# A change to a kernel

A Trainium2 kernel in raw Bass. Each change is traced through the code before it is run; then its result is given, and at the end why.

## The inputs

From the reference program:

~~~python
kernel_name = 'mk_adaln_d1_jaxref_r8_4a8789'
_drawn_inputs = setup_inputs
def setup_inputs(seed: int=0):
    np.random.seed(seed)
    _w = jnp.asarray
    def _L0_attn_setup():
        import jax, jax.numpy as jnp
        import numpy as np
        N_HEAD = 16
        key = jax.random.key(seed)
        k1, k2, k3 = jax.random.split(key, 3)
        B, T, C = (4, 256, 256)
        x = jax.random.normal(k1, (B, T, C), dtype=jnp.float32)
        w_attn = jax.random.normal(k2, (C, 3 * C), dtype=jnp.float32) * (1.0 / np.sqrt(C))
        b_attn = jnp.zeros((3 * C,), dtype=jnp.float32)
        w_proj = jax.random.normal(k3, (C, C), dtype=jnp.float32) * (1.0 / np.sqrt(C))
        b_proj = jnp.zeros((C,), dtype=jnp.float32)
        return {'x': x, 'w_attn': w_attn, 'b_attn': b_attn, 'w_proj': w_proj, 'b_proj': b_proj}
    _L0_attn_in = _L0_attn_setup()
    def _L0_ffn_setup():
        import jax, jax.numpy as jnp
        import numpy as np
        GROUP_SIZE = 64
        def ternary_quant(w_fp32, g=GROUP_SIZE):
            w = w_fp32.astype(jnp.bfloat16)
            w_g = w.reshape(-1, g)
            scale = jnp.clip(jnp.mean(jnp.abs(w_g), axis=-1, keepdims=True), 1e-08, None)
            q = jnp.clip(jnp.round(w_g / scale), -1, 1)
            w_hat = (q * scale).reshape(w.shape)
            return w + jax.lax.stop_gradient(w_hat - w)
        def rms_norm(x):
            eps = jnp.finfo(x.dtype).eps.astype(jnp.float32)
            xf = x.astype(jnp.float32)
            inv = jax.lax.rsqrt(jnp.mean(xf * xf, axis=-1, keepdims=True) + eps)
            return (xf * inv).astype(x.dtype)
        key = jax.random.key(seed)
        k1, k2, k3 = jax.random.split(key, 3)
        B, S, D = (2, 256, 256)
        H = 4 * D
        x = jax.random.normal(k1, (B, S, D), dtype=jnp.float32).astype(jnp.bfloat16)
        w_gate_up = jax.random.normal(k2, (2 * H, D), dtype=jnp.float32) * 0.02
        w_proj = jax.random.normal(k3, (D, H), dtype=jnp.float32) * 0.02
        return {'x': x, 'w_gate_up': w_gate_up, 'w_proj': w_proj}
    _L0_ffn_in = _L0_ffn_setup()
    _L0_c = _w((lambda *s: np.random.randn(*s).astype(np.float32) * 0.05)(4, 256))
    _L0_wmod = _w((lambda *s: np.random.randn(*s).astype(np.float32) * 0.05)(256, 6 * 256) * 256 ** (-0.5))
    _d = {'L0_attn_x': _L0_attn_in['x'], 'L0_attn_w_attn': _L0_attn_in['w_attn'], 'L0_attn_b_attn': _L0_attn_in['b_attn'], 'L0_attn_w_proj': _L0_attn_in['w_proj'], 'L0_attn_b_proj': _L0_attn_in['b_proj'], 'L0_ffn_w_gate_up': _L0_ffn_in['w_gate_up'], 'L0_ffn_w_proj': _L0_ffn_in['w_proj'], 'L0_c': _L0_c, 'L0_wmod': _L0_wmod}
    _x0 = _d['L0_attn_x']
    _d['L0_attn_x'] = jax.random.normal(jax.random.fold_in(jax.random.key(seed), 1), (4, 256, 256), dtype=_x0.dtype)
    del _x0
    return _d
def setup_inputs(seed=0):
    import zlib
    import numpy as np
    out = dict(_drawn_inputs(seed))
    spreads = {'L0_attn_b_attn': (0.0, 0.293), 'L0_attn_b_proj': (0.0, 0.303)}
    factors = {}
    for name, (base, spread) in spreads.items():
        noise = np.random.default_rng([zlib.crc32(name.encode()), seed]).standard_normal(out[name].shape)
        drawn = base * np.exp(spread * noise) if base else spread * noise
        out[name] = jnp.asarray(drawn.astype(out[name].dtype))
    for name, factor in factors.items():
        out[name] = (out[name] * factor).astype(out[name].dtype)
    return out
~~~

## The kernel

This version passes the check below. Parts that the changes do not touch are left out, as marked.

~~~python
from contextlib import ExitStack
import concourse.bass as bass
from concourse import mybir
F32 = mybir.dt.float32
F32R = mybir.dt.float32r
BF16 = mybir.dt.bfloat16
U16 = mybir.dt.uint16
ALU = mybir.AluOpType
ACT = mybir.ActivationFunctionType
AX = mybir.AxisListType
P = 128
BANK = 512
H = 16
# ... lines 14 to 19 left out
NU = H // 2
NRING = 3
NX = 2
QCH = 3
def plan(B, HT):
# ... lines 25 to 50 stand in the diff
        steps += [gu[0], ("pv", i, 1)]
        if ok(i + 2):
            steps.append(("v", i + 2))
        steps.append(gu[1])
        if ok(i + 1):
# ... lines 56 to 62 stand in the diff
    steps += [("gu", B - 1, u) for u in range(HT // 2)] + [("down", B - 1), ("ss", B - 1)]
    return [s for s in steps if s]
def number(steps, kinds):
    return {s: n for n, s in enumerate(s for s in steps if s[0] in kinds)}
def adaln_block(nc, x, w_attn, b_attn, w_proj, b_proj, w_gate_up, w_down, c, wmod, out):
    B, T, C = x.shape
    D = C // H
    CT = C // P
    QB = T // P
    HID = w_down.shape[1]
    HT = HID // P
    GT = 2 * HT
    GU = HT // 2
# ... lines 76 to 78 left out
    KX = KS + SHIFT_PARTS
    NQ = GT * C + CT * HID
    QW = NQ // QCH
# ... lines 82 to 89 stand in the diff
            return ctx.enter_context(nc.sbuf_tensor(name, shape, dt))
        def sem(name):
            return ctx.enter_context(nc.semaphore(name))
        xs = sb("xs", [P, B, QB, C])
        c_sb = sb("c_sb", [B, C])
        wat = sb("wat", [P, CT, 3 * C])
        wpr = sb("wpr", [P, CT, C])
        bqk_rows = sb("bqk_rows", [2, C])
        bqk_by_channel = sb("bqk_by_channel", [2, C])
        bqk = sb("bqk", [P, CT, 2])
        bv = sb("bv", [P, C])
        bpr = sb("bpr", [P, C])
        wguT = sb("wguT", [P, CT, 2 * HID], F32R)
        wdnT = sb("wdnT", [P, HT, C], F32R)
# ... lines 104 to 108 left out
        ident = sb("ident", [P, P])
        ident16 = sb("ident16", [P, P], BF16)
        maskq = sb("maskq", [P, 2, P], BF16)
# ... lines 112 to 118 stand in the diff
        gate = sb("gate", [P, B, 2, C])
        bnst = sb("bnst", [P, QB, 6])
        stat = sb("stat", [P, QB, 2])
# ... lines 122 to 125 left out
        qk32 = sb("qk32", [P, 2 * CT, T])
        qkp = sb("qkp", [P, 3, 2 * CT, T], BF16)
# ... lines 128 to 137 left out
        x1 = [sb(f"x1_{i}", [P, QB, C]) for i in range(2)]
# ... lines 139 to 143 left out
        with ExitStack() as start:
# ... lines 145 to 151 left out
            grow = early("grow", [B, 3, 2 * C])
        probs = sb("probs", [P, NU, UW])
        hb = sb("hb", [P, HT, T])
        hsq = sb("hsq", [P, HT, T])
        hp = sb("hp", [P, 2, HT, T], F32R)
        h2p = sb("h2p", [P, 2, CT, T], F32R)
        qst.append(sb("qst1", [KX, H, T], BF16))
# ... lines 159 to 166 stand in the diff
        const_zero, const_ready, vz_zero, ones_ready = (
            sem(n) for n in ("const_zero", "const_ready", "vz_zero", "ones_ready"))
        ring_full, bank_full = sem("ring_full"), sem("bank_full")
        ring_free = [sem(f"ring_free{i}") for i in range(NRING)]
        bank_free = [sem(f"bank_free{i}") for i in range(NX)]
        csil_ready, grow_ready = sem("csil_ready"), sem("grow_ready")
        wb_ready, wmask_ready, wsign_ready, wmag_ready, what_ready, wq_ready = (
# ... lines 174 to 182 stand in the diff
            sem(n) for n in ("silu_ready", "hhi_ready", "hlo_ready", "sq_ready", "rinv_ready",
                             "out_ready", "out_sent"))
        def ring(*step):
            return U[RING[step] % NRING]
        def bank(*step):
            return X[BANKS[step] % NX]
        def frees(*step):
            if step in RING:
                return ring_free[RING[step] % NRING]
            return bank_free[BANKS[step] % NX]
        def filled(eng, *step):
            if step in RING:
                eng.wait_ge(ring_full, RING[step] + 1)
            else:
                eng.wait_ge(bank_full, BANKS[step] + 1)
        def read(eng, *step):
            if step in RING:
                eng.wait_ge(frees(*step), RING[step] // NRING + 1)
            else:
                eng.wait_ge(frees(*step), BANKS[step] // NX + 1)
# ... lines 203 to 223 stand in the diff
                sp.wait_ge(parts_out, 16 * 3 * (b + 1))
# ... lines 225 to 239 stand in the diff
                for i in range(SHIFT_PARTS):
                    sp.dma_start(qst[b % 2][KS + i:KS + i + 1, :, :], mparts[:, i, :]).then_inc(shift_in, 16)
# ... lines 242 to 250 stand in the diff
                    write_parts(i + 2)
                if i >= 2:
                    send_out(i - 2)
# ... lines 254 to 256 left out
                    send_shift(i + 1)
            for b in range(B - 2, B):
                send_out(b)
# ... lines 260 to 266 stand in the diff
            for m in (ident, ident16):
                nc.gpsimd.affine_select(out=m[:, :], in_=m[:, :], compare_op=ALU.not_equal, fill=1.0, base=0,
                                        pattern=[[-1, P]], channel_multiplier=1).then_inc(const_ready, 1)
            nc.gpsimd.affine_select(out=maskq[:, :, :], in_=maskq[:, :, :], compare_op=ALU.is_ge, fill=MASKED, base=0,
# ... lines 271 to 291 stand in the diff
                pool.wait_ge(pool_step, b + 1)
                for q in range(QB):
                    nc.gpsimd.tensor_tensor(xr[:, q, :], xs[:, b, q, :], gbp[:, :], ALU.add).then_inc(xr_ready, 1)
            def scaled(i):
                mask = wmask[:, i * QW:(i + 1) * QW].rearrange("p (g n) -> p g n", n=GROUP)
                pool.wait_ge(wmask_ready, i + 1)
                nc.gpsimd.tensor_tensor(mask, mask, wscale[:, i * QG:(i + 1) * QG].unsqueeze(2).to_broadcast([P, QG, GROUP]),
                                        ALU.mult).then_inc(wmag_ready, 1)
            def hidden_low(b, u):
                n = GU * b + u
                pool.wait_ge(hhi_ready, n + 1)
                nc.gpsimd.tensor_tensor(hp[:, 1, 2 * u:2 * u + 2, :], hb[:, 2 * u:2 * u + 2, :],
                                        hp[:, 0, 2 * u:2 * u + 2, :].bitcast(F32), ALU.subtract).then_inc(hlo_ready, 1)
            def less_weights(i):
                cols = slice(i * QW, (i + 1) * QW)
                pool.wait_ge(what_ready, i + 1)
                nc.gpsimd.tensor_tensor(wmask[:, cols], wmask[:, cols], wb[:, cols], ALU.subtract)\
                    .then_inc(wmin_ready, 1)
            def square_sum(b, u):
                n = GU * b + u
                pool.wait_ge(sq_ready, n + 1)
                if u >= 2:
                    pool.wait_ge(sum_ready, GU * b + u - 1)
                if u >= 1:
                    nc.gpsimd.tensor_tensor(hsq[:, 0:2, :], hsq[:, 0:2, :], hsq[:, 2 * u:2 * u + 2, :],
                                            ALU.add).then_inc(sum_ready, 1)
                if u == GU - 1:
                    pool.wait_ge(sum_ready, GU * b + u)
                    nc.gpsimd.tensor_tensor(hsq[:, 0, :], hsq[:, 0, :], hsq[:, 1, :], ALU.add).then_inc(sum_ready, 1)
# ... lines 321 to 325 left out
            def rsqrt2(b):
                rsqrt(xn2_var, b + 1, rstd, vareps, rstd2_ready)
# ... lines 328 to 334 left out
            pool.wait_ge(rstd_ready, 2)
            pool.wait_ge(vz_zero, 2)
            nc.gpsimd.memset(kst[1][KS:KX, :, :], 1.0).then_inc(ones_ready, 1)
            pool.wait_ge(ones_ready, 2)
# ... lines 339 to 346 stand in the diff
                    rsqrt1(i + 3)
                residual(i)
                if i == 0:
# ... lines 350 to 383 stand in the diff
                nc.scalar.activation(dst.rearrange("p (d h) -> p d h", h=H), src.rearrange("p (h d) -> p d h", d=D),
                                     ACT.Copy).then_inc(done, 1)
            act.wait_ge(bqk_in, 16)
            by_channel(bqk_by_channel[:, :], bqk_rows[:, :], bqk_ordered)
            act.wait_ge(wqk_in, 16)
# ... lines 389 to 398 left out
            def modulated1(b):
                if b == 0:
                    read(act, "modc", 0)
                else:
                    filled(act, "v", b - 1)
                modulated("trA", b, 2, 0, (hT,))
            def modulated2(b):
# ... lines 406 to 408 left out
                modulated("tr2", b, 6, 4, (h2, h2p[:, 0, :, :]))
            def qk(b):
                filled(act, "qk", b)
# ... lines 412 to 428 stand in the diff
                    filled(act, "pv", b - 1, u // (NU // CT))
                nc.scalar.activation(probs[:, u, :], ring("st", b, u)[:, :, :].rearrange("p a n -> p (a n)")[:, 0:UW],
                                     ACT.Exp, scale=SCALE).then_inc(frees("st", b, u), 1)
# ... lines 432 to 448 left out
            def weight_signs(i):
                cols = slice(i * QW, (i + 1) * QW)
                act.wait_ge(wb_ready, i + 1)
                nc.scalar.activation(wsign[:, cols], wb[:, cols], ACT.Sign).then_inc(wsign_ready, 1)
            def weights(n):
# ... lines 454 to 458 left out
                else:
                    dst = wdnT[:, 2 * (n - 8):2 * (n - 8) + 2, :]
                    src = src.rearrange("p (a n) -> p a n", n=C)
                nc.scalar.activation(dst, src, ACT.Copy).then_inc(frees("wT", n), 1)
            modulated1(0)
            qk(0)
            modulated1(1)
# ... lines 466 to 485 stand in the diff
                        weights(2 * u - 1)
# ... lines 487 to 492 stand in the diff
                        silu(i - 1, u)
                        hidden_high(i - 1, u - 1)
                    hidden_high(i - 1, GU - 1)
# ... lines 496 to 505 left out
        def _(dve):
            steps = [0]
            def link(*instructions):
                for ins in instructions:
# ... lines 510 to 519 stand in the diff
                                            ALU.subtract, ALU.mult).then_inc(done, 1)
            def csil_columns():
                filled(dve, "modT")
                nc.vector.tensor_copy(bqk[:, :, :], bank("modT")[:, CT * B:CT * B + 2 * CT].rearrange("p (t s) -> p t s", s=2))
                nc.vector.tensor_copy(csT[:, :, :], bank("modT")[:, 0:CT * B].rearrange("p (t b) -> p t b", b=B))\
                    .then_inc(frees("modT"), 1)
# ... lines 526 to 531 left out
            def gates():
                filled(dve, "grow")
                raw = bank("grow")[0:B, :]
                sgn, mag, res = grow[:, 0, :], grow[:, 1, :], grow[:, 2, :]
                link(nc.vector.tensor_scalar(sgn, raw, 0.0, 2.0, ALU.is_ge, ALU.mult))
                nc.vector.scalar_tensor_tensor(mag, sgn, -1.0, raw, ALU.add, ALU.mult).then_inc(frees("grow"), 1)
                read(dve, "grow")
                link(nc.vector.tensor_scalar_max(mag, mag, 0.25))
                nc.vector.scalar_tensor_tensor(res, sgn, -1.0, mag, ALU.add, ALU.mult).then_inc(grow_ready, 1)
# ... lines 541 to 551 left out
            def threshold(i):
                mag = wmask[:, i * QW:(i + 1) * QW].rearrange("p (g n) -> p g n", n=GROUP)
                thr = wthr[:, i * QG:(i + 1) * QG]
                nc.vector.tensor_tensor(mag, mag, thr.unsqueeze(2).to_broadcast([P, QG, GROUP]),
                                        ALU.is_gt).then_inc(wmask_ready, 1)
            def signed(i):
                w = wmask[:, i * QW:(i + 1) * QW]
                dve.wait_ge(wsign_ready, i + 1)
                dve.wait_ge(wmag_ready, i + 1)
                nc.vector.tensor_tensor(w, w, wsign[:, i * QW:(i + 1) * QW], ALU.mult).then_inc(what_ready, 1)
            def plus_weights(i):
                w = wmask[:, i * QW:(i + 1) * QW]
                dve.wait_ge(wmin_ready, i + 1)
                nc.vector.tensor_tensor(w, w, wb[:, i * QW:(i + 1) * QW], ALU.add).then_inc(wq_ready, 1)
            def layernorm1(b):
                dve.wait_ge(x_in[b], 16)
                if b >= 1:
# ... lines 569 to 579 stand in the diff
                    filled(dve, "pv", b - 2, CT - 1)
                for kb in range(QB):
                    dst = vz[b % 2][:, kb, :, :].rearrange("p (j a) n -> p j (a n)", a=2)
                    src = bank("v", b)[:, kb * C:(kb + 1) * C].rearrange("p (j a n) -> p j a n", a=2, n=D)
                    bias = bv[:, :].rearrange("p (j a n) -> p j a n", a=2, n=D)
                    for a in range(2):
                        last = nc.vector.tensor_tensor(dst[:, :, 48 * a:48 * a + D], src[:, :, a, :], bias[:, :, a, :],
                                                       ALU.add)
# ... lines 588 to 603 stand in the diff
                    filled(dve, "maxT", b - 1)
                r = ring("m", b, u)
                nc.vector.tensor_reduce(nmax[:, 1, 2 * u:2 * u + 2], r[:, 0, :].rearrange("p (h n) -> p h n", n=T),
                                        axis=AX.X, op=ALU.max, negate=True)
                nc.vector.tensor_reduce(nmax[:, 0, 2 * u:2 * u + 2], r[:, 1, 0:2 * P].rearrange("p (h n) -> p h n", n=P),
                                        axis=AX.X, op=ALU.max, negate=True).then_inc(frees("m", b, u), 1)
            def shifts(b):
# ... lines 611 to 615 left out
                dve.wait_ge(shift_ready, b + 1)
                nc.vector.tensor_tensor(mparts[:, 1, :], m, mparts[:, 0, :], ALU.subtract).then_inc(frees("maxT", b), 1)
            def y(b, t):
                filled(dve, "pv", b, t)
                if b >= 1 and t == 0:
                    filled(dve, "wo", b - 1)
                link(nc.vector.reciprocal(rden[:, :], bank("pv", b, t)[:, T:2 * T]))
                nc.vector.tensor_tensor(yT[:, t, :], bank("pv", b, t)[:, 0:T], rden[:, :], ALU.mult)\
# ... lines 624 to 629 stand in the diff
                last.then_inc(frees("wo", b), 1)
# ... lines 631 to 644 stand in the diff
                    dve.wait_ge(sq_ready, GU * (b - 1) + u + 1)
                    dve.wait_ge(hlo_ready, GU * (b - 1) + u + 1)
                nc.vector.tensor_tensor(hb[:, 2 * u:2 * u + 2, :].rearrange("p a n -> p (a n)"), sg[:, u % 2, :],
                                        ring("gu", b, u)[:, 1, :], ALU.mult).then_inc(frees("gu", b, u), 1)
            def mean_square(b):
                filled(dve, "ss", b)
                nc.vector.tensor_scalar(ms[:, :], bank("ss", b)[:, 0:QB], 1.0 / HID, RMS_EPS, ALU.mult, ALU.add)\
                    .then_inc(frees("ss", b), 1)
            def output(b):
                filled(dve, "down", b)
                dve.wait_ge(rinv_ready, b + 1)
                last = [nc.vector.scalar_tensor_tensor(att[:, q, :], bank("down", b)[:, q * C:(q + 1) * C],
                                                       rinv[:, q:q + 1], gate[:, b, 1, :], ALU.mult, ALU.mult)
                        for q in range(QB)][-1]
                last.then_inc(frees("down", b), 1)
                read(dve, "down", b)
                if b >= 1:
                    dve.wait_ge(out_sent, 16 * b)
                nc.vector.tensor_tensor(ob[:, :, :], att[:, :, :], x1[b % 2][:, :, :], ALU.add).then_inc(out_ready, 1)
# ... lines 664 to 673 left out
            for n in range(3):
                part(1, n)
            values(1)
# ... lines 677 to 698 stand in the diff
                        signed(0)
# ... lines 700 to 720 stand in the diff
                    hidden(i - 1, 1)
# ... lines 722 to 748 stand in the diff
                    nc.tensor.transpose(bank("modT")[:, t * B:(t + 1) * B], c_sb[:, t * P:(t + 1) * P], ident[0:B, 0:B])
                for t in range(CT):
                    last = nc.tensor.transpose(bank("modT")[:, CT * B + 2 * t:CT * B + 2 * t + 2], bqk_by_channel[:, t * P:(t + 1) * P],
                                               ident[0:2, 0:2])
                return last
            def mod_columns(n):
# ... lines 755 to 759 left out
                for j in range(2):
                    for t in range(CT):
                        o = bank("modc", n)[:, (CT * j + t) * B:(CT * j + t + 1) * B]
                        for k in range(CT):
                            first = (3 * n + j) * C + t * P
                            last = mm(o, wmod_sb[:, k, first:first + P], csT[:, k, :], start=(k == 0), stop=(k == CT - 1))
                return last
            def gate_rows():
                pe.wait_ge(gates_in, 16)
                for n, j in enumerate((2, 5)):
                    for k in range(CT):
# ... lines 771 to 779 stand in the diff
                    for q in range(QB):
                        last = nc.tensor.transpose(bank(step, b)[:, t * T + q * P:t * T + (q + 1) * P],
                                                   xn[:, q, t * P:(t + 1) * P], ident[:, :])
# ... lines 783 to 793 left out
            def v(b):
                if b == 0:
                    pe.wait_ge(wv_in, 16)
                for q in range(QB):
                    for k in range(CT):
                        last = mm(bank("v", b)[:, q * C:(q + 1) * C], hT[:, k, q * P:(q + 1) * P], wat[:, k, 2 * C:3 * C],
                                  start=(k == 0), stop=(k == CT - 1))
# ... lines 801 to 807 stand in the diff
                mm(r[:, 0, :].rearrange("p (a n) -> p a n", n=T)[:, :, P:T], ident16[:, :], maskq[:, :, :],
                   start=False, stop=True)
                for a in range(2):
# ... lines 811 to 817 left out
                    last = nc.tensor.transpose(bank("maxT", b)[0:H, q * P:(q + 1) * P], nmax[:, q, :], ident[:, :])
# ... lines 819 to 861 left out
            def gate_up(b, u):
# ... lines 863 to 866 left out
                for g in range(2):
                    for i in range(2):
                        col = g * HID + (2 * u + i) * P
                        for n in range(2 * CT):
                            last = mm(ring("gu", b, u)[:, g, i * T:(i + 1) * T], wguT[:, n % CT, col:col + P],
                                      h2p[:, n // CT, n % CT, :], start=(n == 0), stop=(n == 2 * CT - 1))
                return last
            def down(b):
# ... lines 875 to 892 stand in the diff
                    if n < 8:
                        g, t = divmod(n, CT)
                        src = (4 * g + i) * C + t * P
                        pe.wait_ge(wq_ready, 1 if g < 2 else 2)
                    else:
                        src = GT * C + (i % 2) * HID + (2 * (n - 8) + i // 2) * P
                        pe.wait_ge(wq_ready, QCH)
# ... lines 900 to 906 stand in the diff
            for step in STEPS:
                if step in RING:
                    if RING[step] >= NRING:
                        pe.wait_ge(ring_free[RING[step] % NRING], RING[step] // NRING)
                    run[step[0]](*step[1:]).then_inc(ring_full, 1)
# ... lines 912 to 917 left out
def kernel(**inputs):
# ... lines 919 to 924 left out
    for name in INS:
        a = np.ascontiguousarray(inputs[name])
        arrays[f"in_{name}"] = a
        args.append(nc.dram_tensor(f"in_{name}", a.shape, mb.dt.from_np(a.dtype), kind="ExternalInput").ap())
    shape = arrays["in_L0_attn_x"].shape
    args.append(nc.dram_tensor("out_x", shape, mb.dt.float32, kind="ExternalOutput").ap())
# ... lines 931 to 933 left out
~~~

## The check

Each version is built for the chip and then run in the instruction-level simulator with its race detector on. The run must end, and the outputs must be finite and agree with the reference within bounds. A version can fail by a data race, a semaphore race, a deadlock, NaN or inf, wrong values, a read of memory that it has not written, or a refusal by the build. The simulator fills memory that was never written with NaN and refuses most reads of bytes that still belong to an earlier tile. The race detector takes semaphore waits and drains, with what follows from them, as order. Queue order serves between TensorE's matmuls and transposes, except in the row-tile case below; on another engine it does not order a compute instruction's write after an earlier compute instruction's read, whatever the distance. It also counts as data races, when nothing orders them, two engines on one PSUM bank and 32-partition quadrant, reads included; two matmuls from different row tiles of one tiling mode into one bank and quadrant; and two Pool instructions in which different Q7 cores both read or both write the same 16 partitions, the cores being counted from each operand's start partition. A wait on an engine's compute instruction covers its earlier compute instructions. Most reads of SBUF or PSUM bytes last written under another tensor's name are refused, padding included.

## Change 1, to the kernel above

~~~diff
--- before.py
+++ after.py
@@ -25,26 +25,21 @@
     ok = lambda b: 0 <= b < B
     steps = [("modT",), ("trA", 0), ("modc", 0), ("qk", 0), ("v", 0), ("trA", 1), ("qk", 1), ("grow",), ("modc", 1),
              ("v", 1)]
-    for u in range(NU):
-        steps.append(("m", 0, u))
-        if u < B:
-            steps.append(("gate", u))
-    steps += [("maxT", 0), ("trA", 2), ("qk", 2)]
+    steps += [("m", 0, u) for u in range(NU)] + [("maxT", 0), ("trA", 2), ("qk", 2)]
     for i in range(B):
-        if i >= 1 and ok(i + 2):
-            steps.append(("trA", i + 2))
+        last = i == B - 1
         for u in range(NU):
             steps.append(("st", i, u))
             if ok(i + 1):
                 steps.append(("m", i + 1, u))
             if u == 0 and i >= 1 and ok(i + 2):
                 steps.append(("qk", i + 2))
-            if u == 1 and ok(i - 1):
-                steps.append(("tr2", i - 1))
             if u == 2 and ok(i - 2):
                 steps += [("down", i - 2), ("ss", i - 2)]
-            if u == 5:
+            if u == 5 - last:
                 steps.append(("pv", i, 0))
+            if u == 1 + 3 * last and ok(i - 1):
+                steps.append(("tr2", i - 1))
             if u in (3, 4) and i == 1:
                 steps += [("wT", 2 * u - 2), ("wT", 2 * u - 1)]
         gu = [("gu", i - 1, u) for u in range(HT // 2)] if i >= 1 else [None] * 4
@@ -56,7 +51,10 @@
             steps.append(("maxT", i + 1))
         if i == 0:
             steps += [("wT", n) for n in range(4)]
-        steps += [("wo", i), gu[2], gu[3]]
+        steps.append(("wo", i))
+        if ok(i + 3):
+            steps.append(("trA", i + 3))
+        steps += [gu[2], gu[3]]
         if i == 1:
             steps += [("wT", n) for n in range(8, 12)]
     steps += [("down", B - 2), ("ss", B - 2), ("tr2", B - 1)]
@@ -82,8 +80,9 @@
     QG = QW // GROUP
     STEPS = plan(B, HT)
     RING = number(STEPS, ("qk", "st", "m", "gu"))
-    BANKS = number(STEPS, ("modT", "modc", "grow", "gate", "trA", "v", "pv", "wo", "down", "ss", "tr2", "maxT", "wT"))
+    BANKS = number(STEPS, ("modT", "modc", "grow", "trA", "v", "pv", "wo", "down", "ss", "tr2", "maxT", "wT"))
     scratch = nc.dram_tensor("qk_parts", (2, 3, 2, C, T), BF16, kind="Internal").ap()
+    gate_scratch = nc.dram_tensor("gates", (B, 2 * C), F32, kind="Internal").ap()
     ctx = ExitStack()
     with ctx:
         def sb(name, shape, dt=F32):
@@ -112,7 +111,6 @@
         maskk = sb("maskk", [P, 2, P], BF16)
         onesz = sb("onesz", [P, 2, 32])
         onescol = sb("onescol", [P, 1])
-        pick = sb("pick", [B, B, P])
         expo = sb("expo", [P, QB])
         csT = sb("csT", [P, CT, B])
         modc = sb("modc", [P, 8, B])
@@ -159,8 +157,9 @@
         U = [ctx.enter_context(nc.psum_tensor(f"U{i}", [P, 2, BANK], F32)) for i in range(NRING)]
         X = [ctx.enter_context(nc.psum_tensor(f"X{i}", [P, BANK], F32)) for i in range(NX)]
         x_in = [sem(f"x_in{b}") for b in range(B)]
-        c_in, wmod_in, bqk_in, wqk_in, wv_in, wpr_in, bias_in = (
-            sem(n) for n in ("c_in", "wmod_in", "bqk_in", "wqk_in", "wv_in", "wpr_in", "bias_in"))
+        c_in, wmod_in, bqk_in, wqk_in, wv_in, wpr_in, bv_in, bpr_in, gates_out, gate_in = (
+            sem(n) for n in ("c_in", "wmod_in", "bqk_in", "wqk_in", "wv_in", "wpr_in", "bv_in", "bpr_in",
+                             "gates_out", "gate_in"))
         bqk_ordered, wqk_ordered = sem("bqk_ordered"), sem("wqk_ordered")
         gates_in = sem("gates_in")
         wraw_in = [sem(f"wraw_in{i}") for i in range(QCH)]
@@ -174,9 +173,10 @@
             sem(n) for n in ("wb_ready", "wmask_ready", "wsign_ready", "wmag_ready", "what_ready", "wq_ready"))
         dve_step, pool_step = sem("dve_step"), sem("pool_step")
         var_ready, rstd_ready, xn_ready = sem("var_ready"), sem("rstd_ready"), sem("xn_ready")
+        stack_in = [sem(f"stack_in{i}") for i in range(2)]
         qkhi_ready, wmin_ready, sum_ready = sem("qkhi_ready"), sem("wmin_ready"), sem("sum_ready")
-        part_ready, parts_out, stack_in, shift_ready, shift_in = (
-            sem(n) for n in ("part_ready", "parts_out", "stack_in", "shift_ready", "shift_in"))
+        part_ready, parts_out, shift_ready, shift_in = (
+            sem(n) for n in ("part_ready", "parts_out", "shift_ready", "shift_in"))
         xn2_var, rstd2_ready, xr_ready, x1_ready, xn2_ready, h2lo_ready = (
             sem(n) for n in ("xn2_var", "rstd2_ready", "xr_ready", "x1_ready", "xn2_ready", "h2lo_ready"))
         silu_ready, hhi_ready, hlo_ready, sq_ready, rinv_ready, out_ready, out_sent = (
@@ -203,21 +203,30 @@
         block = ctx.enter_context(nc.Block())
         @block.sync
         def _(sp):
-            sp.dma_start(xs[:, 0, :, :], x[0].rearrange("(q p) c -> p q c", p=P)).then_inc(x_in[0], 16)
+            def load_x(b):
+                sp.dma_start(xs[:, b, :, :], x[b].rearrange("(q p) c -> p q c", p=P)).then_inc(x_in[b], 16)
+            def load_ternary(i):
+                src = (w_gate_up[i * QW // C * P:(i + 1) * QW // C * P, :] if i < QCH - 1 else w_down)
+                sp.dma_start(wraw[:, i * QW:(i + 1) * QW].rearrange("p (t n) -> p t n", n=C if i < QCH - 1 else HID),
+                             src.rearrange("(t p) n -> p t n", p=P)).then_inc(wraw_in[i], 16)
             wa = w_attn.rearrange("(t p) n -> p t n", p=P)
+            load_x(0)
             sp.dma_start(wqk_raw[:, :, :], wa[:, :, 0:2 * C]).then_inc(wqk_in, 16)
-            sp.dma_start(xs[:, 1, :, :], x[1].rearrange("(q p) c -> p q c", p=P)).then_inc(x_in[1], 16)
+            load_x(1)
             sp.dma_start(wat[:, :, 2 * C:3 * C], wa[:, :, 2 * C:3 * C]).then_inc(wv_in, 16)
-            for b in range(2, B):
-                sp.dma_start(xs[:, b, :, :], x[b].rearrange("(q p) c -> p q c", p=P)).then_inc(x_in[b], 16)
+            sp.dma_start(bv[:, :], b_attn[2 * C:3 * C].unsqueeze(0).to_broadcast([P, C])).then_inc(bv_in, 16)
+            load_x(2)
+            sp.dma_start(wmod_sb[:, :, 2 * C:6 * C],
+                         wmod.rearrange("(t p) n -> p t n", p=P)[:, :, 2 * C:6 * C]).then_inc(gates_in, 16)
+            load_ternary(0)
             def write_parts(b):
                 if b >= 2:
-                    sp.wait_ge(stack_in, 16 * 6 * (b - 1))
+                    sp.wait_ge(stack_in[b % 2], 16 * 6 * (b // 2))
                 for i in range(3):
                     if i == 0:
-                        sp.wait_ge(qkhi_ready, b + 1)
+                        sp.wait_ge(qkhi_ready, 2 * CT * (b + 1))
                     else:
-                        sp.wait_ge(part_ready, 3 * b + 1 + i)
+                        sp.wait_ge(part_ready, 6 * b + 4 + i)
                     sp.dma_start(scratch[b % 2, i].rearrange("s (t p) n -> p (s t) n", p=P),
                                  qkp[:, i, :, :]).then_inc(parts_out, 16)
             def read_parts(b):
@@ -225,15 +234,15 @@
                 if b >= 2:
                     filled(sp, "st", b - 2, NU - 1)
                 if b == 1:
-                    filled(sp, "gate", B - 1)
+                    filled(sp, "modc", 1)
                 row = 0
                 for n, top in ((3, 0), (2, 1), (1, 2)):
                     rows = slice(row, row + n * D)
                     sp.dma_start(qst[b % 2][rows, :, :],
-                                 scratch[b % 2, 0:n, 0].rearrange("i (d h) n -> i d (h n)", h=H)).then_inc(stack_in, 16)
+                                 scratch[b % 2, 0:n, 0].rearrange("i (d h) n -> i d (h n)", h=H)).then_inc(stack_in[b % 2], 16)
                     sp.dma_start(kst[b % 2][rows, :, :],
                                  scratch[b % 2, top:top + 1, 1].rearrange("i (d h) n -> i d (h n)", h=H)
-                                 .to_broadcast([n, D, H * T])).then_inc(stack_in, 16)
+                                 .to_broadcast([n, D, H * T])).then_inc(stack_in[b % 2], 16)
                     row += n * D
             def send_shift(b):
                 read(sp, "maxT", b)
@@ -242,9 +251,20 @@
             def send_out(b):
                 sp.wait_ge(out_ready, b + 1)
                 sp.dma_start(out[b].rearrange("(q p) c -> p q c", p=P), ob[:, :, :]).then_inc(out_sent, 16)
-            for b in range(2):
-                write_parts(b)
-                read_parts(b)
+            write_parts(0)
+            read_parts(0)
+            for i in range(1, QCH):
+                load_ternary(i)
+            load_x(3)
+            sp.wait_ge(grow_ready, 1)
+            sp.dma_start(gate_scratch[:, :], grow[:, 2, :]).then_inc(gates_out, 16)
+            write_parts(1)
+            sp.wait_ge(gates_out, 16)
+            sp.dma_start(gate[:, :, :, :].rearrange("p b a n -> p (b a n)"),
+                         gate_scratch.rearrange("b n -> (b n)").unsqueeze(0).to_broadcast([P, 2 * B * C])).then_inc(gate_in, 16)
+            read_parts(1)
+            sp.dma_start(bpr[:, :], b_proj.unsqueeze(0).to_broadcast([P, C])).then_inc(bpr_in, 16)
+            sp.dma_start(wpr[:, :, :], w_proj.rearrange("(t p) n -> p t n", p=P)).then_inc(wpr_in, 16)
             send_shift(0)
             for i in range(B):
                 if i + 2 < B:
@@ -260,7 +280,7 @@
             sp.wait_ge(out_sent, 16 * B)
         @block.gpsimd
         def _(pool):
-            zeros = (ident, ident16, maskq, maskk, onesz, pick)
+            zeros = (ident, ident16, maskq, maskk, onesz)
             for m in zeros:
                 nc.gpsimd.memset(m[:], 0.0).then_inc(const_zero, 1)
             pool.wait_ge(const_zero, len(zeros))
@@ -271,21 +291,18 @@
                                     pattern=[[0, 2], [-1, P]], channel_multiplier=1).then_inc(const_ready, 1)
             nc.gpsimd.affine_select(out=maskk[:, :, :], in_=maskk[:, :, :], compare_op=ALU.is_ge, fill=MASKED, base=0,
                                     pattern=[[0, 2], [1, P]], channel_multiplier=-1).then_inc(const_ready, 1)
-            nc.gpsimd.affine_select(out=pick[:, :, :], in_=pick[:, :, :], compare_op=ALU.not_equal, fill=1.0, base=0,
-                                    pattern=[[-1, B], [0, P]], channel_multiplier=1).then_inc(const_ready, 1)
             for a in range(2):
                 nc.gpsimd.memset(onesz[:, a, D * a:D * a + D], 1.0).then_inc(const_ready, 1)
             nc.gpsimd.memset(onescol[:, :], 1.0).then_inc(const_ready, 1)
             nc.gpsimd.memset(expo[:, :], -0.5).then_inc(const_ready, 1)
-            pool.wait_ge(const_ready, 9)
+            pool.wait_ge(const_ready, 8)
             def rsqrt(ready, count, out_, in_, done):
                 pool.wait_ge(ready, count)
                 nc.gpsimd.tensor_tensor(out_[:, :], in_[:, :], expo[:, :], ALU.pow).then_inc(done, 1)
             def residual(b):
                 if b == 0:
-                    pool.wait_ge(bias_in, 32)
-                    read(pool, "gate", B - 1)
-                    read(pool, "gate", B - 2)
+                    pool.wait_ge(bpr_in, 16)
+                    pool.wait_ge(gate_in, 16)
                 if b >= 1:
                     pool.wait_ge(x1_ready, b)
                 nc.gpsimd.tensor_tensor(gbp[:, :], gate[:, b, 0, :], bpr[:, :], ALU.mult).then_inc(pool_step, 1)
@@ -339,8 +356,9 @@
             rsqrt1(2)
             scaled(0)
             for i in range(B):
-                if i >= 1:
-                    rsqrt2(i - 1)
+                if i == 1:
+                    scaled(2)
+                    less_weights(1)
                 if i >= 2:
                     inverse_rms(i - 2)
                 if i + 3 < B:
@@ -350,34 +368,26 @@
                     less_weights(0)
                     scaled(1)
                 if i == 1:
-                    less_weights(1)
-                    scaled(2)
                     less_weights(2)
                 if i >= 1:
-                    for u in range(GU):
+                    for u in range(GU // 2):
                         hidden_low(i - 1, u)
                         square_sum(i - 1, u)
-            rsqrt2(B - 1)
+                rsqrt2(i)
+                if i >= 1:
+                    for u in range(GU // 2, GU):
+                        hidden_low(i - 1, u)
+                        square_sum(i - 1, u)
             inverse_rms(B - 2)
-            for u in range(GU):
-                hidden_low(B - 1, u)
+            for u in range(GU - 1):
                 square_sum(B - 1, u)
             inverse_rms(B - 1)
         @block.scalar
         def _(act):
             act.dma_start(c_sb[:, :], c).then_inc(c_in, 16)
             act.dma_start(bqk_rows[:, :], b_attn[0:2 * C].rearrange("(s n) -> s n", s=2)).then_inc(bqk_in, 16)
-            wm = wmod.rearrange("(t p) n -> p t n", p=P)
-            act.dma_start(wmod_sb[:, :, 0:2 * C], wm[:, :, 0:2 * C]).then_inc(wmod_in, 16)
-            act.dma_start(wmod_sb[:, :, 2 * C:6 * C], wm[:, :, 2 * C:6 * C]).then_inc(gates_in, 16)
-            act.dma_start(bv[:, :], b_attn[2 * C:3 * C].unsqueeze(0).to_broadcast([P, C])).then_inc(bias_in, 16)
-            act.dma_start(bpr[:, :], b_proj.unsqueeze(0).to_broadcast([P, C])).then_inc(bias_in, 16)
-            for i in range(QCH):
-                src = (w_gate_up[i * QW // C * P:(i + 1) * QW // C * P, :].rearrange("(t p) n -> p t n", p=P)
-                       if i < QCH - 1 else w_down.rearrange("(t p) n -> p t n", p=P))
-                act.dma_start(wraw[:, i * QW:(i + 1) * QW].rearrange("p (t n) -> p t n", n=C if i < QCH - 1 else HID),
-                              src).then_inc(wraw_in[i], 16)
-            act.dma_start(wpr[:, :, :], w_proj.rearrange("(t p) n -> p t n", p=P)).then_inc(wpr_in, 16)
+            act.dma_start(wmod_sb[:, :, 0:2 * C],
+                          wmod.rearrange("(t p) n -> p t n", p=P)[:, :, 0:2 * C]).then_inc(wmod_in, 16)
             act.wait_ge(c_in, 16)
             nc.scalar.activation(c_sb[:, :], c_sb[:, :], ACT.Silu).then_inc(csil_ready, 1)
             def by_channel(dst, src, done):
@@ -412,17 +422,11 @@
                 if b == 0:
                     read(act, "modT")
                 if b >= 1:
-                    act.wait_ge(part_ready, 3 * b)
+                    act.wait_ge(part_ready, 6 * b)
                     act.wait_ge(parts_out, 16 * 3 * b)
-                for o, done in ((qkp[:, 0, :, :], qkhi_ready), (qk32, frees("qk", b))):
-                    for t in range(2 * CT):
-                        last = nc.scalar.activation(o[:, t, :], ring("qk", b)[:, t // CT, (t % CT) * T:(t % CT + 1) * T],
-                                                    ACT.Identity, bias=bqk[:, t % CT, t // CT:t // CT + 1])
-                    last.then_inc(done, 1)
-            def gates(b):
-                filled(act, "gate", b)
-                nc.scalar.activation(gate[:, b, :, :].rearrange("p a n -> p (a n)"), bank("gate", b)[:, :],
-                                     ACT.Copy).then_inc(frees("gate", b), 1)
+                for t in range(2 * CT):
+                    nc.scalar.activation(qkp[:, 0, t, :], ring("qk", b)[:, t // CT, (t % CT) * T:(t % CT + 1) * T],
+                                         ACT.Identity, bias=bqk[:, t % CT, t // CT:t // CT + 1]).then_inc(qkhi_ready, 1)
             def probabilities(b, u):
                 filled(act, "st", b, u)
                 if b >= 1:
@@ -466,20 +470,17 @@
             qk(1)
             for i in range(QCH):
                 cast_weights(i)
-            for b in range(B):
-                gates(b)
-            for i in range(QCH):
-                weight_signs(i)
+            weight_signs(0)
             modulated1(2)
             qk(2)
+            for i in range(1, QCH):
+                weight_signs(i)
             for i in range(B):
-                if i >= 1 and i + 2 < B:
-                    modulated1(i + 2)
                 for u in range(NU):
                     probabilities(i, u)
                     if u == 0 and i >= 1 and i + 2 < B:
                         qk(i + 2)
-                    if u == 1 and i >= 1:
+                    if u == 1 + 3 * (i == B - 1) and i >= 1:
                         modulated2(i - 1)
                     if u in (3, 4) and i == 1:
                         weights(2 * u - 2)
@@ -487,6 +488,8 @@
                 if i == 0:
                     for n in range(4):
                         weights(n)
+                if i + 3 < B:
+                    modulated1(i + 3)
                 if i >= 1:
                     silu(i - 1, 0)
                     for u in range(1, GU):
@@ -510,10 +513,11 @@
                     ins.then_inc(dve_step, 1)
                 steps[0] += len(instructions)
                 dve.wait_ge(dve_step, steps[0])
-            def layernorm(src, ready, n, rsq, done):
+            def moments(src, ready):
                 link(*[nc.vector.bn_stats(bnst[:, q, :], src[:, q, :]) for q in range(QB)])
                 link(*[nc.vector.bn_aggr(stat[:, q, :], bnst[:, q, :]) for q in range(QB)])
                 nc.vector.tensor_scalar_add(vareps[:, :], stat[:, :, 1], LN_EPS).then_inc(ready, 1)
+            def normalized(src, n, rsq, done):
                 dve.wait_ge(rsq, n)
                 for q in range(QB):
                     nc.vector.tensor_scalar(xn[:, q, :], src[:, q, :], stat[:, q, 0:1], rstd[:, q:q + 1],
@@ -569,11 +573,12 @@
                     filled(dve, "trA", b - 1)
                 if b >= 4:
                     filled(dve, "tr2", b - 4)
-                layernorm(xs[:, b, :, :], var_ready, b + 1, rstd_ready, xn_ready)
+                moments(xs[:, b, :, :], var_ready)
+                normalized(xs[:, b, :, :], b + 1, rstd_ready, xn_ready)
             def values(b):
                 filled(dve, "v", b)
                 if b == 0:
-                    dve.wait_ge(bias_in, 32)
+                    dve.wait_ge(bv_in, 16)
                 if b <= 1:
                     dve.wait_ge(vz_zero, 2)
                 else:
@@ -588,16 +593,21 @@
                 last.then_inc(frees("v", b), 1)
             def part(b, n):
                 if n == 0:
+                    filled(dve, "qk", b)
+                    for t in range(2 * CT):
+                        dve.wait_ge(qkhi_ready, 2 * CT * b + CT * (t // CT + 1))
+                        ins = nc.vector.scalar_tensor_tensor(
+                            qk32[:, t, :], ring("qk", b)[:, t // CT, (t % CT) * T:(t % CT + 1) * T],
+                            bqk[:, t % CT, t // CT:t // CT + 1], qkp[:, 0, t, :], ALU.add, ALU.subtract)
+                        ins.then_inc(part_ready if t < 2 * CT - 1 else frees("qk", b), 1)
+                elif n == 1:
                     read(dve, "qk", b)
-                    dve.wait_ge(qkhi_ready, b + 1)
-                    ins = nc.vector.tensor_tensor(qk32[:, :, :], qk32[:, :, :], qkp[:, 0, :, :], ALU.subtract)
-                elif n == 1:
-                    dve.wait_ge(part_ready, 3 * b + 1)
-                    ins = nc.vector.tensor_copy(qkp[:, 1, :, :], qk32[:, :, :])
+                    dve.wait_ge(part_ready, 6 * b + 3)
+                    nc.vector.tensor_copy(qkp[:, 1, :, :], qk32[:, :, :]).then_inc(part_ready, 2)
                 else:
-                    dve.wait_ge(part_ready, 3 * b + 2)
-                    ins = nc.vector.tensor_tensor(qkp[:, 2, :, :], qk32[:, :, :], qkp[:, 1, :, :], ALU.subtract)
-                ins.then_inc(part_ready, 1)
+                    dve.wait_ge(part_ready, 6 * b + 5)
+                    nc.vector.tensor_tensor(qkp[:, 2, :, :], qk32[:, :, :], qkp[:, 1, :, :], ALU.subtract)\
+                        .then_inc(part_ready, 1)
             def maxima(b, u):
                 filled(dve, "m", b, u)
                 if b >= 1 and u == 0:
@@ -624,6 +634,7 @@
                     .then_inc(frees("pv", b, t), 1)
                 read(dve, "pv", b, t)
             def add_attention(b):
+                dve.wait_ge(gate_in, 16)
                 filled(dve, "wo", b)
                 last = [nc.vector.tensor_tensor(att[:, q, :], bank("wo", b)[:, q * C:(q + 1) * C], gate[:, b, 0, :],
                                                 ALU.mult) for q in range(QB)][-1]
@@ -631,14 +642,20 @@
                 read(dve, "wo", b)
                 dve.wait_ge(xr_ready, QB * (b + 1))
                 nc.vector.tensor_tensor(x1[b % 2][:, :, :], att[:, :, :], xr[:, :, :], ALU.add).then_inc(x1_ready, 1)
-            def layernorm2(b):
+            def moments2(b):
                 dve.wait_ge(x1_ready, b + 1)
+                moments(x1[b % 2], xn2_var)
+            def normalized2(b):
                 filled(dve, "trA", min(b + 3, B - 1))
-                layernorm(x1[b % 2], xn2_var, b + 1, rstd2_ready, xn2_ready)
+                normalized(x1[b % 2], b + 1, rstd2_ready, xn2_ready)
             def h2_low(b):
                 read(dve, "tr2", b)
                 nc.vector.tensor_tensor(h2p[:, 1, :, :], h2[:, :, :], h2p[:, 0, :, :].bitcast(F32), ALU.subtract)\
                     .then_inc(h2lo_ready, 1)
+            def hidden_low(b, u):
+                dve.wait_ge(hhi_ready, GU * b + u + 1)
+                nc.vector.tensor_tensor(hp[:, 1, 2 * u:2 * u + 2, :], hb[:, 2 * u:2 * u + 2, :],
+                                        hp[:, 0, 2 * u:2 * u + 2, :].bitcast(F32), ALU.subtract).then_inc(hlo_ready, 1)
             def hidden(b, u):
                 dve.wait_ge(silu_ready, GU * b + u + 1)
                 if b >= 1:
@@ -677,22 +694,25 @@
             for u in range(NU):
                 maxima(0, u)
             shifts(0)
+            part(2, 0)
             magnitudes(0)
             threshold(0)
             for i in range(B):
                 a, m, f, d = i + 2 < B, i + 1 < B, i >= 1, i >= 2
-                if f:
-                    layernorm2(i - 1)
                 for u in range(NU):
                     if m:
                         maxima(i + 1, u)
-                    if a and u >= 1 and u <= 3:
+                    if a and u == 1 and i >= 1:
+                        part(i + 2, 0)
+                    if a and u in (2, 3):
                         part(i + 2, u - 1)
-                    if f and u == 3:
-                        h2_low(i - 1)
-                    if d and u == 3:
+                    if u == 4 and d:
                         mean_square(i - 2)
-                        output(i - 2)
+                    if u == 5:
+                        if f:
+                            h2_low(i - 1)
+                        if d:
+                            output(i - 2)
                     if u == 4 and i + 3 < B:
                         layernorm1(i + 3)
                     if i == 0 and u == 4:
@@ -700,21 +720,18 @@
                     if i == 0 and u == 6:
                         magnitudes(1)
                     if i == 1 and u == 0:
-                        signed(1)
-                    if i == 1 and u == 2:
                         plus_weights(1)
+                        signed(2)
                     if u == 6:
                         y(i, 0)
-                if i == 1:
-                    signed(2)
                 if i == 0:
                     plus_weights(0)
-                if f:
-                    hidden(i - 1, 0) if i != 1 else None
-                y(i, 1)
+                    threshold(1)
                 if i == 1:
                     plus_weights(2)
-                    hidden(0, 0)
+                if f:
+                    hidden(i - 1, 0)
+                y(i, 1)
                 if a:
                     values(i + 2)
                 if f:
@@ -722,27 +739,32 @@
                 if m:
                     shifts(i + 1)
                 if i == 0:
-                    threshold(1)
                     magnitudes(2)
                 add_attention(i)
+                moments2(i)
+                if i == 0:
+                    threshold(2)
+                    signed(1)
                 if f:
                     hidden(i - 1, 2)
+                normalized2(i)
+                if f:
                     hidden(i - 1, 3)
-                if i == 0:
-                    threshold(2)
-            layernorm2(B - 1)
             mean_square(B - 2)
             output(B - 2)
             h2_low(B - 1)
             for u in range(GU):
                 hidden(B - 1, u)
+                if u >= 1:
+                    hidden_low(B - 1, u - 1)
+            hidden_low(B - 1, GU - 1)
             mean_square(B - 1)
             output(B - 1)
         @block.tensor
         def _(pe):
             mm = nc.tensor.matmul
             def mod_transposed():
-                pe.wait_ge(const_ready, 9)
+                pe.wait_ge(const_ready, 8)
                 pe.wait_ge(csil_ready, 1)
                 pe.wait_ge(bqk_ordered, 1)
                 for t in range(CT):
@@ -771,9 +793,6 @@
                         last = mm(bank("grow")[0:B, n * C:(n + 1) * C], csT[:, k, :], wmod_sb[:, k, j * C:(j + 1) * C],
                                   start=(k == 0), stop=(k == CT - 1))
                 return last
-            def gate_all(b):
-                pe.wait_ge(grow_ready, 1)
-                return mm(bank("gate", b)[:, :], pick[:, b, :], grow[:, 2, :], start=True, stop=True)
             def transposed(step, b):
                 pe.wait_ge(xn_ready if step == "trA" else xn2_ready, QB * (b + 1))
                 for t in range(CT):
@@ -801,7 +820,7 @@
                 return last
             def scores(b, u):
                 q_, k_, r = qst[b % 2], kst[b % 2], ring("m", b, u)
-                pe.wait_ge(stack_in, 16 * 6 * (b + 1))
+                pe.wait_ge(stack_in[b % 2], 16 * 6 * (b // 2 + 1))
                 for a in range(2):
                     h = 2 * u + a
                     mm(r[:, 0, a * T:(a + 1) * T], q_[0:KS, h, P:T], k_[0:KS, h, :], start=(a == 0), stop=False)
@@ -875,18 +894,23 @@
                 if b == 0:
                     for n in (10, 11):
                         read(pe, "wT", n)
-                for q in range(QB):
-                    for i in range(HT):
-                        if q == 0 and i % 2 == 0:
-                            pe.wait_ge(hlo_ready, GU * b + i // 2 + 1)
+                for i in range(HT):
+                    if i % 2 == 0:
+                        pe.wait_ge(hlo_ready, GU * b + i // 2 + 1)
+                    for q in range(QB):
                         for part in range(2):
                             last = mm(bank("down", b)[:, q * C:(q + 1) * C], hp[:, part, i, q * P:(q + 1) * P],
-                                      wdnT[:, i, :], start=(i == 0 and part == 0), stop=(i == HT - 1 and part == 1))
+                                      wdnT[:, i, :], start=(i == 0 and q == 0 and part == 0),
+                                      stop=(i == HT - 1 and q == QB - 1 and part == 1))
                 return last
             def squares(b):
-                pe.wait_ge(sum_ready, GU * (b + 1))
+                tiles = (0,) if b < B - 1 else (0, 1, HT - 2, HT - 1)
+                pe.wait_ge(sq_ready, GU * (b + 1))
+                pe.wait_ge(sum_ready, GU * (b + 1) if b < B - 1 else GU * b + GU - 2)
                 for q in range(QB):
-                    last = mm(bank("ss", b)[:, q:q + 1], hsq[:, 0, q * P:(q + 1) * P], onescol[:, :], start=True, stop=True)
+                    for i in tiles:
+                        last = mm(bank("ss", b)[:, q:q + 1], hsq[:, i, q * P:(q + 1) * P], onescol[:, :],
+                                  start=(i == 0), stop=(i == tiles[-1]))
                 return last
             def weights(n):
                 for i in range(4):
@@ -900,7 +924,7 @@
                     last = nc.tensor.transpose(bank("wT", n)[:, 0:BANK // 2].bitcast(BF16)[:, i * P:(i + 1) * P],
                                                wmask[:, src:src + P], ident16[:, :])
                 return last
-            run = {"modT": mod_transposed, "modc": mod_columns, "grow": gate_rows, "gate": gate_all,
+            run = {"modT": mod_transposed, "modc": mod_columns, "grow": gate_rows,
                    "trA": lambda b: transposed("trA", b), "tr2": lambda b: transposed("tr2", b), "qk": q_and_k,
                    "v": v, "m": scores, "maxT": maxima, "st": shifted_scores, "pv": weighted_values,
                    "wo": projection, "gu": gate_up, "down": down, "ss": squares, "wT": weights}
~~~

### Trace

**Step 1. The hunks in order.**
- plan: "gate" steps are dropped. trA(i+3) moves behind wo(i). pv(i,0) sits at `u == 5 - last`, and tr2(i-1) at `u == 1 + 3 * last` behind it.
- Allocations: `pick` is gone and DRAM `gate_scratch` is new. Semaphores bv_in, bpr_in, gates_out, gate_in and a two-element stack_in are new.
- SP: loads are reordered, `gate` is filled by a broadcast DMA through DRAM, and the part counts become 6 per batch.
- Pool: const_ready drops to 8, residual waits change, rsqrt2 moves, and the last batch's hidden_low and final sums leave.
- ACT: the qk32 pass and `gates` leave, and weight signs and modulated1/2 move.
- DVE: part(b,0) reads ring "qk". layernorm2 splits into moments2 and normalized2. h2_low and output move to u == 5, and hidden_low(B-1) is new.
- PE: gate_all leaves. down swaps its loops, squares uses several tiles, and scores waits on stack_in[b%2].

**Step 2. Sizes.** x is (4,256,256), so B=4, T=C=256, CT=QB=2. HID=1024 gives HT=8, GU=4. H=16 gives NU=8. There are NX=2 single banks and NRING=3.

**Step 3. Constants.** Is 8 the right const_ready count? ident and ident16 give 2, the two masks 2, onesz 2, onescol 1, expo 1, so 8. The remaining zeros are counted by `len(zeros)`.

**Step 4. The qk ring, now read by two engines.** Can ACT and DVE meet in one bank? ACT reads t=0,1 in bank 0 and t=2,3 in bank 1, adding one to qkhi_ready each time. DVE waits `2 * CT * b + CT * (t // CT + 1)`: for b=0, 2 before bank 0 and 4 before bank 1; for b=3, 14 and 16. ACT has left each bank before DVE enters. DVE's t=3 release therefore also covers ACT's reads. The operand mix is one PSUM tensor, one SBUF tensor and a [P,1] scalar, within the one-PSUM-input limit that the Trainium skill's PSUM page gives for VectorE.

**Step 5. part_ready.** Per batch it rises by 3, then 2, then 1, so 6. The waits 6b+3 and 6b+5 on DVE, 6b+5 and 6b+6 on SP (`6 * b + 4 + i`), and 6b on ACT all match. Does part(b,0) overwrite qk32 before part(b-1,2) has read it? The qkhi wait follows ACT's `act.wait_ge(part_ready, 6 * b)`, which orders it.

**Step 6. stack_in split.** write_parts(2) waits stack_in[0] ≥ 96 and write_parts(3) waits stack_in[1] ≥ 96. scores(2) waits stack_in[0] ≥ 192. Six DMAs of 16 per read give these totals.

**Step 7. Gate rows.** SP waits grow_ready, writes gate_scratch, waits gates_out 16, then broadcasts into gate. Pool's residual(0) and DVE's add_attention wait gate_in. DRAM is written before it is read.

The start-up tensors share space with later ones, and their allocation lines are left out. Whether qst1 overlaps a tensor that cast_weights still reads, now that SP waits modc 1 rather than gate B-1, cannot be decided here.

**Step 8. down and squares.** down opens with start only at i=0, q=0, part=0. That clears the bank's bits, so the q=1 columns are overwritten first and then accumulated, the idiom the Trainium skill's PSUM page allows for disjoint columns.

squares(3) takes tiles 0, 1, 6, 7. Pool's u=1 and u=2 folds bring 2–5 into 0–1, with sum_ready at 12+2=14, which is `GU * b + GU - 2`. Tiles 6 and 7 stay separate, so the sum is complete.

**Step 9. hlo_ready from two engines.** Could DVE's first increment for batch 3 pass a Pool one? DVE runs output(2) before it, which needs down(2), which waited hlo_ready 12. All Pool increments have landed.

**Step 10. moments2 and normalized2.** For i=0, between them come threshold(2) and signed(1); neither writes stat. Pool reaches rsqrt2(0) after scaled(1), whose threshold(1) precedes moments2(0) on DVE. normalized2(0) overwrites xn behind trA 3, which PE runs after wo 0. normalized2(1) follows h2_low(0), hence tr2(0). No cycle shows at i=0.

**Step 11. Single-bank order in a middle trip.** i=2: u=1 appends tr2(1), u=2 appends down(0) and ss(0), u=5 appends pv(2,0). pv(2,0) needs the bank of down(0). DVE at u=5 runs h2_low(1), whose tr2(1) is already issued, then output(0), which frees it. No cycle.

**Step 12. Single-bank order in the last trip.** i=3, last=True. u=2 appends `("down", i - 2), ("ss", i - 2)`, that is down(1) and ss(1). At u=4 `if u == 5 - last:` appends pv(3,0), and only then `if u == 1 + 3 * last and ok(i - 1):` appends tr2(2). No other BANKS kind falls between, since the wT steps need i == 1. Numbered n, n+1, n+2, n+3 over two banks, pv(3,0) takes down(1)'s bank and tr2(2) takes ss(1)'s.

Who frees down(1)? Only `last.then_inc(frees("down", b), 1)` in output(1). ss(1) is freed by mean_square(1) at u=4.

DVE at i=3 has no maxima or parts. After mean_square(1) it reaches u=5:
`if f: h2_low(i - 1)` and then `if d: output(i - 2)`.
h2_low(2) begins with `read(dve, "tr2", b)`, which waits for ACT's modulated2(2) to release tr2(2).

PE issues steps in order, so tr2(2) comes after pv(3,0). The chain is: pv(3,0) waits for output(1); output(1) stands behind h2_low(2) on DVE; h2_low(2) waits for tr2(2); tr2(2) stands behind pv(3,0) on PE.

Could something break it? ACT cannot release a tr2(2) that was never issued: modulated2(2) at u=4 blocks too. Could a count from another step satisfy the DVE wait? tr2(2)'s slot gets its next increment only from tr2(2)'s own reader. The bank wait of PE's non-ring branch is in left-out lines; it must exist, mirroring the ring branch `pe.wait_ge(ring_free...)`, or the banks would be overwritten throughout.

**Step 13. Weighing.** The cycle of step 12 is independent of timing: queue order on PE and DVE fixes it. The possible overlap in step 7 would depend on unseen offsets and is ranked below it. The counts, PSUM sharing and sums closed. The forecast is that the last trip, i=3, stops for ever around pv(3,0), with DVE waiting on tr2(2).

Verdict before the run: it deadlocks (chance of passing: 6 in 100).

### Result

The version deadlocked.

~~~text
DeadlockException: Deadlock detected!
simulate(): machine quiescent with 11 timeline(s) still parked — deadlock:
  Core 0: ACT waits for PE, PE waits for ACT.
  Core 0: ACT is stuck at I-539 (Activation, kernel.py:406): bank_full (Sem125) is 43 and must be >= 45. PE I-2427 (Matmult, kernel.py:868) would add 1, but comes 34 instructions after I-2393, where PE is stuck; 8 more instructions would add to it.
  Core 0: PE is stuck at I-2393 (EventSemaphore, just before kernel.py:868): bank_free1 (Sem130) is 20 and must be >= 21. ACT I-586 (Activation, kernel.py:406) would add 1, but comes 35 instructions after I-539, where ACT is stuck; 5 more instructions would add to it.
  Core 0: SP is stuck at I-141 (DMACopy, kernel.py:253): out_ready (Sem164) is 1 and must be >= 2. DVE I-1066 (TensorTensor, kernel.py:680) would add 1, but comes 5 instructions after I-1059, where DVE is stuck; 2 more instructions would add to it.
  Core 0: DVE is stuck at I-1059 (TensorTensor, kernel.py:653): bank_free0 (Sem129) is 22 and must 
~~~

## Trying a fix

Step 12 found this. PE's bank_free1 wait, 20 against 21, is pv(3,0), number 43, wanting down(1)'s bank; ACT's bank_full 45 is tr2(2), number 44. DVE's bank_free0 line is cut, but 22 fits h2_low(2). Running output first on DVE frees down(1).

~~~diff
--- before.py
+++ after.py
@@ -710,8 +710,8 @@
                         mean_square(i - 2)
                     if u == 5:
+                        if d:
+                            output(i - 2)
                         if f:
                             h2_low(i - 1)
-                        if d:
-                            output(i - 2)
                     if u == 4 and i + 3 < B:
                         layernorm1(i + 3)
~~~

output(1) needs down(1), ss(1) and Pool's inverse_rms(1), all reachable before pv(3,0). Its release lets PE run pv(3,0) and tr2(2), so h2_low(2) can follow. No count or space changes. x1[1] is overwritten only after y's dve_step wait, which covers output(1)'s read. The tail already has this order. The remaining risk is a race or an overlap of start-up tensors in left-out lines that the deadlock hid. Chance of passing: 82 in 100.

The patched version passed the check.

The run confirms the swap: the deadlock is gone and no race or overlap showed, though the patched version was not run on a chip. It cures the fault, and the plan's new places for `pv` and `tr2` stay. `h2_low` now also stands behind `output`'s waits, in trip i=2 too. Another place would be the plan, with `tr2`(2) ahead of `down`(1) at u=1, and `modulated2`(2) back at u=1 on ACT, at the price of part of the change. The plan alone would not do: `ss`(1) at u=2 would then take the bank of `tr2`(2), which ACT would free only at u=4, behind probabilities whose scores PE issues after `ss`(1).

## Why change 1 failed

The rule comes from the code: each engine meets its waits in program order, so a release must not stand on its own queue behind a wait for a step that itself needs that release. Before the change `h2_low` also preceded `output`, but `tr2` was issued at u=1, ahead of `down` at u=2. A chip would hang too: the Trainium skill's debugging page lists unsatisfiable semaphore waits as a cause of hangs.

The trace in hindsight. Step 12 decided it and holds. It inferred PE's bank wait from left-out lines, and the message shows that wait. The message names ACT's I-586 as one instruction that would add to bank_free1, but that one stands behind ACT's own stuck instruction; the release that comes due first is the one in DVE's `output`(1). Step 7 left open whether `qst1` overlaps start-up tensors still being read. The patched version keeps `filled(sp, "modc", 1)` and the check accepts it, which settles nothing about the chip.

To carry over. When a plan moves a step that takes a rotating bank, number the bank steps in every trip whose order differs, here the last, and check that the release of the step that held the same bank before, here two earlier, does not stand, on its own engine's queue, behind a wait for a step issued later.
